# A change to a kernel

A Trainium2 kernel in raw Bass. Each change is traced through the code before it is run; then its result is given, and at the end why.

## The inputs

From the reference program:

~~~python
kernel_name = 'mk_early_fusion_d2_tok_img768_r4_3fa488'
~~~

The reference program's inputs, by name, type and shape:

~~~text
x: float32 [16, 1, 224, 224]
txt: float32 [16, 128, 192]
L0_tok_W: float32 [192, 256]
L0_attn_W_A: float32 [192, 12]
L0_attn_W_V: float32 [192, 192]
L0_attn_W_proj: float32 [192, 192]
L0_attn_b_proj: float32 [192]
L0_ffn_in_weight: float32 [768, 192]
L0_ffn_in_bias: float32 [768]
L0_ffn_out_weight: float32 [768, 192]
L1_attn_sc_token: float32 [1, 196, 192]
L1_attn_W_qkv: float32 [192, 576]
L1_attn_W_proj: float32 [192, 192]
L1_attn_b_proj: float32 [192]
L1_ffn_w_router: float32 [4, 192]
L1_ffn_gamma1: float32 [192]
L1_ffn_beta1: float32 [192]
L1_ffn_w1: float32 [1344, 192]
L1_ffn_b1: float32 [1344]
L1_ffn_w2: float32 [384, 960]
L1_ffn_b2: float32 [384]
~~~

## The kernel

This version passes the check below. Parts that the changes do not touch are left out, as marked.

~~~python
import numpy as np
import concourse.bass as bass
from concourse import mybir
from contextlib import ExitStack
B = 16
IMG, TXT, SC = 196, 128, 196
N = IMG + TXT
C = 192
P, T = 108, 3
KC = 96
KP = 128
H, D = 12, 16
NK1 = N + SC
TK1, KT1 = P, 5
LAST1 = NK1 - (KT1 - 1) * TK1
TK2, KT2 = P, T
FH = 768
FT = FH // 128
E, CAP = 4, N // 2
SCK = (128, C - 128)
PAD = 8 * ((CAP + 7) // 8) - CAP
ROUNDS = (CAP + PAD) // 8
NF = N // 2 + 1
FW = 82
SCALE = float(D) ** -0.5
Q_PARTS = (0, 0, 0, 1, 1, 2)
K_PARTS = (0, 1, 2, 0, 1, 0)
GROUPS = 3
NP = 12
EPS4, EPS5 = 1e-5, 1e-6
ORDER_1 = (
    "a ln2_1 m m m s v_0.0 s ln2_3 s s v_0.1 m s m p v_1.0 s recip s",
    "t2_0 m a s t2_1 m m s",
    "m s a s hid0 m hid1 pack2",
    "m hid2 shared hid3 s m s hid4 m m p norm a m",
    "hid5 m s s m proj4_0.0 m den proj4_0.1 s spread0 spread1 proj4_1 s s ln4_0 a s ln4_1 r ln4_2 hx s",
    "out_0.0 m m out_0.1 a m p out_0.2 ln4_3 out_0.3 m out_1.0 m out_1.1",
    "s m s ln3_0 tok.0 s tok.1 m m s hab t4_0 t4_1 ln3_1 s m a m log m s t5_0",
    "exp p m s s ln3_3 t5_1 s m s a",
    "s prob m t3_0 hc m s t3_1 a ln1_0 m qk0 m m qk1 s s qk2 s s ln1_1 p r",
    "s todram s prt a s s",
    "a s t1_0 t1_1 s s ln1_3 zv s",
    "val_0.0 zs val_0.1 s val_1 pack0 zt s m m m dft_0.0 m p pack1 m a m s m dft_0.1 m s m dft_1.0 m m",
    "m dft_1.1 s of s a s",
    "s m s m m a s inv_0.0 s m p s m s m s",
    "inv_0.1 inv_1.0 inv_1.1 s r proj_0.0 proj_0.1 proj_1 xload s ln2_0 a",
)
OFF_1 = {"den": -1, "recip": -1, "spread": -1, "norm": -1, "proj4": -1, "ln4": -1, "hx": -1, "t4": -1, "t5": -1,
         "log": -1, "exp": -1, "prob": -1, "prt": -1, "v": 0, "pack2": 0, "hab": 0,
         "t2": 1, "hid": 1, "out": 1, "hc": 1, "ln3": 1, "t3": 1, "qk": 1, "todram": 1, "pack0": 1, "pack1": 1,
         "tok": 2, "ln1": 2, "t1": 2, "zv": 2, "val": 2, "zs": 2, "zt": 2, "dft": 2, "of": 2, "inv": 2,
         "proj": 2, "ln2_0": 2, "ln2": 1, "xload": 3}
ORDER_2 = (
    "a m m m v_0.0 s m p den m s m pack2 v_0.1 m m s scale0 v_1.0 m scale1",
    "p spread0 s m s m m s s qk0 s spread1 s recip qk1 p r a s s todram qk2",
# ... lines 56 to 65 left out
BY_DVE = ("zt", "inv", "proj", "out", "proj4", "log", "prt", "fin", "qk")
BY_ACT = ("tok", "t1", "zv", "val", "dft", "t2", "hid", "t3", "v", "t4", "t5")
def has(i, lo, hi):
    return not isinstance(i, int) or lo <= i <= hi
def stem(name):
    return name.rstrip("0123456789").rstrip("_") if name[:2] != "ln" else name[:3]
def number(name):
    tail = name[len(name.rstrip("0123456789")):]
    return int(tail) if tail else 0
def base(step):
    return step if step in BY_DVE + BY_ACT else stem(step)
class Signal:
    def __init__(self, sem, per, primed=1, first=0):
        self.sem, self.per, self.primed, self.first, self.passed = sem, per, primed, first, 0
    def at(self, i, n):
        return (i + self.primed) * self.per + n
class Ring:
    def __init__(self, name, banks, uses, signal, first):
        self.banks, self.nb, self.side, self.shared = banks, banks.shape[1], 0, ()
        self.start = {use: u for u, (use, _) in enumerate(uses)}
        self.uses = [who for _, who in uses]
        self.full = signal(name + "_full", len(uses), first=first)
        self.free = {e: signal(f"{name}_free_{e}", self.uses.count(e), first=first) for e in sorted(set(self.uses))}
    def passed(self, n):
        self.full.passed = n
        for e, s in self.free.items():
            s.passed = self.uses[:n].count(e)
    def skip(self, eng, who, i, use):
        u = self.start[use]
        if who == "pe":
            for v in range(u - self.nb, u):
                self.emptied_at(eng, i if v >= 0 else i - 1, v % len(self.uses))
            eng.wait_ge(self.full.sem, self.full.at(i, u))
            eng.sem_inc(self.full.sem, 1)
        elif self.uses[u] == who:
            s = self.free[who]
            eng.wait_ge(s.sem, s.at(i, self.uses[:u].count(who)))
            eng.sem_inc(s.sem, 1)
    def emptied_at(self, eng, i, u):
        s = self.free[self.uses[u]]
        eng.wait_ge(s.sem, s.at(i, self.uses[:u + 1].count(self.uses[u])))
    def filled(self, eng, i, use):
        eng.wait_ge(self.full.sem, self.full.at(i, self.start[use] + 1))
    def emptied(self, eng, i, use):
        self.emptied_at(eng, i, self.start[use])
    def bank(self, eng, i, use):
        u = self.start[use]
        if self.sharing(i):
            self.emptied_at(eng, i if u else i - 1, u - 1 if u else len(self.uses) - 1)
            return self.banks[:, self.side, :]
        if u >= self.nb:
            self.emptied_at(eng, i, u - self.nb)
        else:
            p = len(self.uses) - 1
            while p % self.nb != u % self.nb:
                p -= 1
            self.emptied_at(eng, i - 1, p)
        return self.banks[:, u % self.nb, :]
    def at(self, i, use):
        return self.banks[:, self.side if self.sharing(i) else self.start[use] % self.nb, :]
    def sharing(self, i):
        return isinstance(i, int) and i in self.shared
    def all_emptied(self, eng, i, n):
        for e, s in self.free.items():
            eng.wait_ge(s.sem, s.at(i, self.uses[:n].count(e)))
class Attention:
    def __init__(self, name, kt, rows, halves, values, order, offsets, lin, mps, signal, first):
        self.kt, self.rows, self.halves, self.values, self.offsets = kt, rows, halves, values, offsets
        self.mu = 4 * T if halves == 1 else 6 * T
# ... lines 135 to 187 left out
        self.first = signal(name + "_first", 3)
# ... lines 189 to 192 left out
    def live(self, item, i):
        kind, what, _ = item
        if kind == "p":
            return False
        if kind == "step":
            return what != "shared" and has(i + self.offsets[what if what in self.offsets else base(what)], 0, B - 1)
        return has({"s": i, "a": i - (what == GROUPS * self.kt - 1)}.get(kind, i + (what == 0 or kind == "m" and what[0] == 0)), 0, B - 1)
    def batch(self, i, q):
        return i if q else i + 1
def build(nc, A):
    fp32, bf16, i32 = mybir.dt.float32, mybir.dt.bfloat16, mybir.dt.int32
    ALU, ACT, AX = mybir.AluOpType, mybir.ActivationFunctionType, mybir.AxisListType
    ctx = ExitStack()
    with ctx:
        def sb(name, shape, dt=fp32):
            return ctx.enter_context(nc.sbuf_tensor(name, shape, dt))
        primed = []
        def signal(name, per=1, prime=1, first=0):
            s = Signal(ctx.enter_context(nc.semaphore(name)), per, prime - first, first)
            if per and prime:
                primed.append(s)
            return s
        w_tok = sb("w_tok", [128, 2, C])
        w_a = sb("w_a", [KP, 2, H])
        w_v0 = sb("w_v0", [KP, 2, C])
# ... lines 218 to 230 left out
        ident = sb("ident", [128, 128])
        identb = sb("identb", [128, 128], bf16)
        dft = sb("dft", [KP, T, 2, 2, FW])
# ... lines 234 to 238 left out
        bc = sb("bc", [128, GROUPS, N])
# ... lines 240 to 249 left out
        minus_half = sb("minus_half", [P, 2, T])
        xT1 = sb("xT1", [KP, 2, N])
        xT2 = sb("xT2", [KP, 2, N])
        xS = sb("xS", [KP, 2, NK1])
# ... lines 254 to 260 left out
        of = sb("of", [KP, 2, 2, C])
        aT = sb("aT", [KP, 2, N])
# ... lines 263 to 267 left out
        kpack = sb("kpack", [KP, H, NK1], bf16)
        v1 = sb("v1", [KP, KT1, H, 32])
# ... lines 270 to 275 left out
        prob = sb("prob", [128, NP, N])
        av = sb("av", [128, GROUPS, N])
        ha = sb("ha", [P, T, C])
        hc = sb("hc", [P, T, C])
        hab = sb("hab", [P, T, C])
# ... lines 281 to 288 left out
        hx = sb("hx", [P, T, C])
        yA = sb("yA", [KP, 2, N])
# ... lines 291 to 304 left out
        lin = ctx.enter_context(nc.psum_tensor("lin", [128, 2, 512], fp32))
        mps = ctx.enter_context(nc.psum_tensor("mps", [128, 3, 512], fp32))
        sps = ctx.enter_context(nc.psum_tensor("sps", [128, 2, 512], fp32))
        aps = ctx.enter_context(nc.psum_tensor("aps", [128, 512], fp32))
        def dram(name, shape, dt=fp32):
            return nc.dram_tensor(name, shape, dt, kind="Internal").ap()
# ... lines 311 to 318 left out
        one = Attention("own_shared", KT1, TK1, 2, v1, ORDER_1, OFF_1, lin, mps, signal, -2)
        two = Attention("own", KT2, TK2, 1, v1, ORDER_2, OFF_2, lin, mps, signal, -1)
        front, moe = one.lin, two.lin
        front.side, front.shared = 0, (B - 1, B)
        moe.side, moe.shared = 1, (-1, 0)
        PICKED = (range(B // 2 + 1, B - 1), range(1, 6))
# ... lines 325 to 358 left out
        def iteration(eng, who, i, att, quad, sums, maxima, rows, step):
            for n, entry in enumerate(att.items):
                first, last = (isinstance(i, int) and i == k for k in (att.first_pass, B))
                if not (first and n < att.begin or last and n >= att.end):
                    item(eng, who, i, att, quad, sums, maxima, rows, step, entry)
        def woven(i):
            def held(entry):
                kind, what, _ = entry
                if i == B - 1:
                    return kind == "m" and what[0] == 0 and ("r", 2, 0) not in passed
                return kind == "a" and what == two.kt - 1 and not any(x[1] == "proj4_1" for x in passed)
# ... lines 370 to 379 left out
        def turn(eng, run_one, run_two, start=None):
            for i in (B - 1, B):
                if start:
                    start()
                for att, entry in woven(i):
                    if att is one:
                        run_one(i, entry)
                    else:
                        run_two(i - B, entry)
        def first_loop(eng, run, after):
            for i in range(-2, 1):
                run(i)
                after.get(i, nothing)()
            with eng.Fori(1, PICKED[0][0]) as i:
                run(i)
            after.get(PICKED[0][0] - 1, nothing)()
            for i in range(PICKED[0][0], B - 1):
                run(i)
                after.get(i, nothing)()
        def second_loop(eng, run, after):
            for i in PICKED[1]:
                run(i)
                after.get(i, nothing)()
            with eng.Fori(PICKED[1][-1] + 1, B - 2) as i:
                run(i)
            for i in range(B - 2, B + 1):
                run(i)
        def nothing(*_):
            pass
        def comes_first(att, j):
            return att is two and isinstance(j, int) and j == 0
        loads_first, loads, setup_dve, setup_pe, setup_act, setup_pool, sc_first, sc_rest, sc_mid, sc_pieces, sc_scr, sc_pack = (
            signal(n, 0) for n in ("loads_first", "loads", "setup_dve", "setup_pe", "setup_act", "setup_pool", "sc_first",
                                   "sc_rest", "sc_mid", "sc_pieces", "sc_scr", "sc_pack"))
        x_in = signal("x_in", 48, prime=0)
        hab_ready = signal("hab_ready", 16)
        hc_ready = signal("hc_ready", 16)
        ln1_done = signal("ln1_done")
        ln2_done = signal("ln2_done")
        ln3_done = signal("ln3_done")
        ln4_done = signal("ln4_done", 2)
        spread_known = [signal(f"ln{n + 1}_spread") for n in range(4)]
        root_known = [signal(f"ln{n + 1}_root") for n in range(4)]
# ... lines 423 to 438 left out
        tail_in = signal("tail_in", 32)
        yT_ready = signal("yT_ready", 2)
        fin_ready = signal("fin_ready")
        stored = signal("stored", 16)
        held = signal("held")
        dve_link = signal("dve_link", 0)
        gate_pe, gate_pool, gate_sp = signal("gate_pe", 0), signal("gate_pool", 0), signal("gate_sp", 0)
        MEMSETS_POOL, SETUP_POOL, SETUP_DVE = 13, 17, 9
        block = ctx.enter_context(nc.Block())
        FIRST = [(w_tok, A["w_tok"]), (ident, A["ident"]), (w_a, A["w_a"]), (w_v0, A["w_v0"]), (dft, A["dft"]),
                 (idft, A["idft"]), (w_p0, A["w_p0"])]
        LOADS = [
            (w_in, A["w_in"]), (b_in, A["b_in"]), (w_qkv, A["w_qkv"]), (w_out, A["w_out"]),
            (w_r, A["w_r"]), (gamma, A["gamma"]), (beta, A["beta"]), (w_p1, A["w_p1"]), (w_1, A["w_1"]),
            (cum, A["cum"]), (cum8, A["cum8"])]
        HALF = B * E // 2
        NFIRST, NLOAD = len(FIRST), len(LOADS) + 6
        w_2s = prob[:, 0:6, 0:C]
        w_2as = prob[:, 6:9, 0:C]
        def tiles2(bank):
            return bank.rearrange("p (t c) -> p t c", t=2)[:, :, 0:C]
        @block.sync
        def _(sp):
            for s in primed:
                sp.sem_inc(s.sem, s.at(s.first, 0) + s.passed)
            for dst, src in FIRST:
                sp.dma_start(dst.ap(), src).then_inc(loads_first.sem, 16)
            for dst, src in LOADS[:4]:
                sp.dma_start(dst.ap(), src).then_inc(loads.sem, 16)
            sp.dma_start(xS[0:KC, :, N:NK1], A["sc"]).then_inc(loads.sem, 16)
            for dst, src in LOADS[4:]:
                sp.dma_start(dst.ap(), src).then_inc(loads.sem, 16)
            sp.dma_start(w_2[:, :, :], A["w_2"][:, 0]).then_inc(loads.sem, 16)
            sp.dma_start(w_2s, A["w_2"][:, 1]).then_inc(loads.sem, 16)
            sp.dma_start(w_2a[:, :, :], A["w_2a"][0]).then_inc(loads.sem, 16)
            sp.dma_start(w_2as, A["w_2a"][1]).then_inc(loads.sem, 16)
            sp.dma_start(b_2[:, :, :], A["b_2"].partition_broadcast(P)).then_inc(loads.sem, 16)
            def shared_keys():
                sp.wait_ge(setup_pool.sem, MEMSETS_POOL)
                sp.wait_ge(sc_pieces.sem, 2)
                for m in range(2):
                    sp.dma_start(scr_k[:, 128 * m:128 * m + SCK[m], 0:SC].rearrange("s p n -> p s n"),
                                 piece[0:SCK[m], m, :, 0:SC]).then_inc(sc_scr.sem, 16)
                sp.wait_ge(sc_scr.sem, 32)
                for r, s in enumerate(K_PARTS):
                    sp.dma_start(kpack[r * D:(r + 1) * D, :, N:NK1],
                                 scr_k[s, :, 0:SC].rearrange("(d h) n -> d h n", d=D)).then_inc(sc_pack.sem, 16)
                sp.wait_ge(sc_pack.sem, 16 * 6)
            def to_dram(att, j):
                sp.wait_ge(att.pack_in[-1].sem, att.pack_in[-1].at(j - 1, 64))
# ... lines 489 to 499 left out
            def pack(att, j, q):
                sp.wait_ge(att.scr_in.sem, att.scr_in.at(j, 128))
                sp.sem_inc(gate_sp.sem)
                sp.wait_ge(att.exped.sem, att.exped.at(j - 1, 4 * att.kt * (q + 1)))
                if comes_first(att, j):
                    sp.wait_ge(one.exped.sem, one.exped.at(B - 1, 4 * KT1 * (q + 1)))
                sp.dma_start(qpack[0:6 * D, 4 * q:4 * q + 4, 0:N],
                             scr_q.rearrange("s (d h) n -> (s d) h n", d=D)[:, 4 * q:4 * q + 4, :]).then_inc(att.pack_in[q].sem, 16)
                for r, n in ((0, 3), (3, 2), (5, 1)):
                    sp.dma_start(kpack[r * D:(r + n) * D, 4 * q:4 * q + 4, 0:N],
                                 scr_k[0:n].rearrange("s (d h) n -> (s d) h n", d=D)[:, 4 * q:4 * q + 4, :]
                                 ).then_inc(att.pack_in[q].sem, 16)
            def denominators(att, name, k, j):
# ... lines 513 to 524 left out
                else:
# ... lines 526 to 529 left out
                    for hd in range(4):
                        n = 32 if hd == 0 and att is one else D
                        sp.dma_start(bc[32 * hd:32 * hd + n, :, :], rec_d[hd].partition_broadcast(n)).then_inc(att.bc_in.sem, 16)
            def first_step(name, k, c, what, j, i):
                if name == "shared":
# ... lines 535 to 541 left out
                elif name == "hc":
                    front.emptied(sp, i, "out_1")
                    sp.wait_ge(hab_ready.sem, hab_ready.at(j - 1, 16))
                    sp.dma_start(hc[:, :, :], h[:, :, :]).then_inc(hc_ready.sem, 16)
                elif name == "hab":
                    front.emptied(sp, i, "proj4_1")
                    sp.wait_ge(hc_ready.sem, hc_ready.at(j, 16))
                    sp.dma_start(hab[:, :, :], hc[:, :, :]).then_inc(hab_ready.sem, 16)
                elif name == "hx":
                    sp.wait_ge(hx_ready.sem, hx_ready.at(j, 1))
                    sp.dma_start(hx_d[j], hx[:, :, :]).then_inc(spilled.sem, 16)
                elif name == "prt":
                    front.emptied(sp, i, "prt")
                    sp.sem_inc(gate_sp.sem)
                    sp.dma_start(pr_d[bass.ds(j * E, E), :], prT[:, :]).then_inc(spilled.sem, 16)
                elif name == "t5" and k == 1:
                    front.emptied(sp, i, "t5_1")
                    sp.dma_start(y_d[j], yA[:, :, :]).then_inc(spilled.sem, 16)
            def counts(j):
                for k, a, b, e in ((0, 0, 24, 0), (0, 24, 48, 1), (0, 48, 96, 2), (1, 0, 96, 3), (1, 96, 97, 0)):
                    sp.dma_start(cntb[a:b, k, :], cnt_d[j, e].partition_broadcast(b - a)).then_inc(moe_in.sem, 16)
            def fetch_picks(k):
                sp.wait_ge(spilled.sem, spilled.at(B // 2 * (k + 1) - 1, 48))
                sp.dma_start(pall[HALF * k:HALF * (k + 1), :], pr_d[HALF * k:HALF * (k + 1), :]).then_inc(picks_in.sem, 16)
            def store_picks(k):
                sp.wait_ge(picked.sem, 4 * k + 3)
                sp.dma_start(cnt_d.rearrange("b e n -> (b e) n")[HALF * k:HALF * (k + 1), :],
                             cntall[HALF * k:HALF * (k + 1), :]).then_inc(picks_out.sem, 16)
                sp.wait_ge(picked.sem, 4 * k + 4)
                sp.dma_start(gm_d[:, :, B * 4 * k:B * 4 * (k + 1)], gmall[:, :, B * 4 * k:B * 4 * (k + 1)]).then_inc(picks_out.sem, 16)
                sp.wait_ge(picks_out.sem, 32 * (k + 1))
            def begin_second():
                store_picks(0)
                sp.dma_start(yB[:, :, :], y_d[0]).then_inc(moe_in.sem, 16)
                counts(0)
# ... lines 577 to 599 left out
            second_loop(sp, lambda i: iteration(sp, "sp", i, two, *none, second_step), {PICKED[1][-1]: lambda: store_picks(1)})
            sp.wait_ge(stored.sem, stored.at(B - 1, 16))
        @block.gpsimd
        def _(pool):
            def load_x(j):
                pool.dma_start(pT[:, :, :], A["x"][j]).then_inc(x_in.sem, 16)
                pool.dma_start(hin[IMG - P:P, 1, :], A["txt"][j, 0:2 * P - IMG, :]).then_inc(x_in.sem, 16)
                pool.dma_start(hin[:, 2, :], A["txt"][j, 2 * P - IMG:TXT, :]).then_inc(x_in.sem, 16)
            load_x(0)
            for n, (x, value) in enumerate(((of[64:KP, :, :, :], 0.0), (aT[KC:KP, :, :], 0.0), (aT[KC:KC + 1, :, :], 1.0),
                                            (xS[KC:KP, :, :], 0.0), (v1[:, :, :, :], 0.0),
                                            (kpack[KC:KP, :, :], 0.0), (yA[KC:KP, :, :], 0.0),
                                            (v1[:, 0:KT1 - 1, :, D:D + 1], 1.0), (v1[0:LAST1, KT1 - 1, :, D:D + 1], 1.0),
                                            (kpack[6 * D:6 * D + 3, :, :], 1.0), (yA[KC:KC + 1, :, :], 1.0),
                                            (bc[:, :, :], 1.0), (minus_half[:, :, :], -0.5))):
                if n:
                    pool.wait_ge(setup_pool.sem, n)
                nc.gpsimd.memset(x, value).then_inc(setup_pool.sem, 1)
            pool.wait_ge(setup_pool.sem, MEMSETS_POOL)
            def shared_pieces():
                for m, p in enumerate(SCK):
                    pool.wait_ge(sc_rest.sem, m + 1)
                    nc.gpsimd.tensor_copy(piece[0:p, m, 1, 0:SC], rest[0:p, m, 0:SC]).then_inc(sc_mid.sem, 1)
                    pool.wait_ge(sc_mid.sem, m + 1)
                    nc.gpsimd.tensor_tensor(piece[0:p, m, 2, 0:SC], rest[0:p, m, 0:SC], piece[0:p, m, 1, 0:SC],
                                            ALU.subtract).then_inc(sc_pieces.sem, 1)
            def both_layers():
                pool.wait_ge(loads.sem, 16 * NLOAD)
                nc.gpsimd.tensor_tensor(w_2[:, :, :], w_2[:, :, :], w_2s, ALU.add).then_inc(setup_pool.sem, 1)
                nc.gpsimd.tensor_tensor(w_2a[:, :, :], w_2a[:, :, :], w_2as, ALU.add).then_inc(setup_pool.sem, 1)
                nc.gpsimd.tensor_tensor(b_2[:, 0], b_2[:, 0], b_2[:, 1], ALU.add).then_inc(setup_pool.sem, 1)
                pool.wait_ge(setup_pool.sem, SETUP_POOL - 1)
                nc.gpsimd.memset(prob[KC:KP, :, :], 0.0).then_inc(setup_pool.sem, 1)
                pool.wait_ge(setup_pool.sem, SETUP_POOL)
            def parts(att, ring, j, i, m):
                ring.emptied(pool, i, f"qk{m}")
                pool.wait_ge(att.scr_in.sem, att.scr_in.at(j, 0))
                if comes_first(att, j):
                    pool.wait_ge(one.scr_in.sem, one.scr_in.at(B - 1, 128))
                pool.sem_inc(gate_pool.sem)
                nc.gpsimd.tensor_copy(piece[:, m, 1, :], rest[:, m, :]).then_inc(att.second.sem, 1)
                pool.wait_ge(att.second.sem, att.second.at(j, m + 1))
                nc.gpsimd.tensor_tensor(piece[:, m, 2, :], rest[:, m, :], piece[:, m, 1, :],
                                        ALU.subtract).then_inc(att.third.sem, 1)
            def reciprocal_roots(n, j):
                pool.wait_ge(spread_known[n].sem, spread_known[n].at(j, 1))
                pool.sem_inc(gate_pool.sem)
                nc.gpsimd.tensor_scalar(vars4[:, n, 0], mean[n][:, :, 1], EPS4, None, ALU.add).then_inc(vars_known[n].sem, 1)
                if n == 3:
                    nc.gpsimd.tensor_scalar(vars4[:, n, 1], mean[n][:, :, 1], 1.0 + EPS5, EPS4 * EPS5, ALU.mult,
                                            ALU.add).then_inc(vars_known[n].sem, 1)
                w = 2 if n == 3 else 1
                pool.wait_ge(vars_known[n].sem, vars_known[n].at(j, w))
                nc.gpsimd.tensor_tensor(root[n][:, 0:w, :], vars4[:, n, 0:w, :], minus_half[:, 0:w, :],
                                        ALU.pow).then_inc(root_known[n].sem, 1)
            def first_step(name, k, c, what, j, i):
                if name == "shared":
                    shared_pieces()
                    both_layers()
                elif name in ("ln1", "ln2", "ln3", "ln4"):
                    if k == 1:
                        reciprocal_roots(number(name) - 1, j)
                elif name == "xload":
                    front.filled(pool, i, "tok")
                    pool.wait_ge(ln1_done.sem, ln1_done.at(j - 1, 1))
                    front.emptied(pool, i, "proj_1")
                    pool.sem_inc(gate_pool.sem)
                    load_x(j)
                elif name == "hx":
                    pool.wait_ge(ln4_done.sem, ln4_done.at(j, 1))
                    pool.wait_ge(spilled.sem, spilled.at(j, 0))
                    nc.gpsimd.tensor_tensor(hx[:, :, :], ha[:, :, :], xna[:, :, :], ALU.add).then_inc(hx_ready.sem, 1)
                elif name == "qk":
                    parts(one, front, j, i, k)
            def second_step(name, k, c, what, j, i):
                if name == "qk":
                    parts(two, moe, j, i, k)
                elif name == "hold":
                    moe.emptied(pool, i - 1, "out_1")
                    if comes_first(two, j):
                        pool.wait_ge(hab_ready.sem, hab_ready.at(B - 1, 16))
                    pool.wait_ge(fin_ready.sem, fin_ready.at(j - 1, 1))
                    pool.sem_inc(gate_pool.sem)
                    nc.gpsimd.tensor_copy(acc2[:, :, :], acc[:, :, :]).then_inc(held.sem, 1)
            none = (nothing,) * 4
            first_loop(pool, lambda i: iteration(pool, "pool", i, one, *none, first_step), {})
            turn(pool, lambda i, x: item(pool, "pool", i, one, *none, first_step, x), lambda i, x: item(pool, "pool", i, two, *none, second_step, x))
            second_loop(pool, lambda i: iteration(pool, "pool", i, two, *none, second_step), {})
            pool.wait_ge(x_in.sem, x_in.at(B - 1, 48))
        @block.scalar
        def _(act):
            def shared_keys():
                for m, p in enumerate(SCK):
                    act.wait_ge(setup_pe.sem, m + 1)
                    nc.scalar.copy(piece[0:p, m, 0, 0:SC], mps[0:p, m, 0:SC]).then_inc(sc_first.sem, 1)
                act.wait_ge(setup_pool.sem, MEMSETS_POOL)
                for m, p in enumerate((TK1, LAST1)):
                    act.wait_ge(setup_pe.sem, m + 3)
                    nc.scalar.copy(v1[0:p, KT1 - 2 + m, :, 0:D],
                                   sps[0:p, m, 0:C].rearrange("p (h d) -> p h d", d=D)).then_inc(setup_act.sem, 1)
            def transposed(ring, i, what, dst, k):
                ring.filled(act, i, what)
                nc.scalar.copy(dst[0:KC, k, 0:N], ring.at(i, what)[0:KC, 0:N]).then_inc(ring.free["act"].sem, 1)
            def hidden(ring, i, what, f, bias):
                ring.filled(act, i, what)
                nc.scalar.activation(g[:, f, :], ring.at(i, what)[:, 0:N], ACT.Gelu,
                                     bias=b_in[:, f:f + 1] if bias else 0.0).then_inc(ring.free["act"].sem, 1)
            def first_parts(att, ring, j, i, what, m):
                ring.filled(act, i, what)
                if att is one and isinstance(j, int) and j == 0:
                    act.wait_ge(sc_scr.sem, 32)
                if comes_first(att, j):
                    act.wait_ge(one.scr_in.sem, one.scr_in.at(B - 1, 128))
                act.wait_ge(att.scr_in.sem, att.scr_in.at(j, 0))
                nc.scalar.copy(piece[:, m, 0, :], ring.at(i, what)[:, 0:N]).then_inc(att.first.sem, 1)
            def values(att, ring, j, i, what, k):
                act.wait_ge(att.summed.sem, att.summed.at(j, 0))
                if comes_first(att, j):
                    act.wait_ge(one.summed.sem, one.summed.at(B - 1, one.units))
                ring.filled(act, i, what)
                for s in range(2 - k):
                    done = nc.scalar.copy(att.values[0:att.rows, 2 * k + s, :, 0:D],
                                          tiles2(ring.at(i, what))[0:att.rows, s, :].rearrange("p (h d) -> p h d", d=D))
                done.then_inc(ring.free["act"].sem, 1)
            def by_two(ring, i, what, k, dst):
                tiles = slice(0, 2) if k == 0 else slice(2, 3)
                ring.filled(act, i, what)
                nc.scalar.copy(dst[0:P, tiles, 0:C], tiles2(ring.at(i, what))[0:P, 0:2 - k]).then_inc(ring.free["act"].sem, 1)
            def first_step(name, k, c, what, j, i):
                if name == "shared":
# ... lines 730 to 736 left out
                    b = tiles2(front.at(i, "tok"))
# ... lines 738 to 775 left out
            def second_step(name, k, c, what, j, i):
                if c != two.parts[what] - 1:
                    return
                if name == "hid":
                    moe.filled(act, i, "out_1")
                    if comes_first(two, j):
                        front.filled(act, B - 2, "out_1")
                    hidden(moe, i, what, k, False)
                elif name == "qk":
                    first_parts(two, moe, j, i, what, k)
                elif name == "v":
                    values(two, moe, j, i, what, k)
            def quad(att, i, n):
                if att is one and isinstance(i, int) and i == 0 and n == 0:
                    act.wait_ge(setup_pool.sem, SETUP_POOL)
                if comes_first(att, i) and n == 0:
                    act.wait_ge(one.summed.sem, one.summed.at(B - 1, one.units))
                act.wait_ge(att.scored.sem, att.scored.at(i, n + 1))
                act.wait_ge(att.summed.sem, att.summed.at(i, n - NP + 1))
                rows = att.tile[n // 4 % att.kt]
                nc.scalar.activation(prob[0:rows, n % NP, :], sps[0:rows, n % 2, 0:N], ACT.Exp,
                                     scale=SCALE).then_inc(att.exped.sem, 1)
            def sums(att, j, i, slot):
                if slot % att.kt == att.kt - 1:
                    q = slot // att.kt
                    act.wait_ge(att.summed.sem, att.summed.at(j, 4 * (slot + 1)))
                    if q == 0 and att is one:
                        att.lin.emptied(act, i, "proj4_1")
                    elif q == 0:
                        act.wait_ge(att.normed.sem, att.normed.at(i - 1, 1))
                        if comes_first(att, j):
                            front.emptied(act, B, "proj4_1")
                    nc.scalar.copy(av[:, q, :], aps[:, 0:N]).then_inc(att.copied.sem, 1)
            def rows(att, i, q):
                att.mps.filled(act, i, ("r", q))
                act.wait_ge(att.rows_in.sem, att.rows_in.at(att.batch(i, q), 16 * q))
                if q == 0 and comes_first(att, att.batch(i, q)):
                    act.wait_ge(one.rows_in.sem, one.rows_in.at(B - 1, 16 * GROUPS))
                nc.scalar.copy(mT[:, :], att.mps.at(i, ("r", q))[0:12, 0:N // 2].bitcast(bf16)).then_inc(att.mps.free["act"].sem, 1)
                att.mps.emptied(act, i, ("r", q))
                act.dma_start(qpack[6 * D:6 * D + 3, 4 * q:4 * q + 4, :], mT[:, :]).then_inc(att.rows_in.sem, 16)
            first_loop(act, lambda i: iteration(act, "act", i, one, quad, sums, nothing, rows, first_step),
                       {-2: lambda: act.wait_ge(loads.sem, 16 * NLOAD)})
            turn(act, lambda i, x: item(act, "act", i, one, quad, sums, nothing, rows, first_step, x),
                 lambda i, x: item(act, "act", i, two, quad, sums, nothing, rows, second_step, x))
            second_loop(act, lambda i: iteration(act, "act", i, two, quad, sums, nothing, rows, second_step), {})
        @block.vector
        def _(dve):
            for x in (xT1[KC:KP, :, :], vz[KC:KP, :, :], xT2[KC:KP, :, :], qpack[KC:KP, :, :], cntb[:, :, :],
                      selall[:, :], gateall[:, :], work[:, :]):
                nc.vector.memset(x, 0.0).then_inc(setup_dve.sem, 1)
            dve.wait_ge(setup_dve.sem, SETUP_DVE - 1)
            def shared_keys():
                dve.wait_ge(loads_first.sem, 16 * NFIRST)
                nc.vector.tensor_copy(identb[:, :], ident[:, :]).then_inc(setup_dve.sem, 1)
                for m, p in enumerate(SCK):
                    dve.wait_ge(sc_first.sem, m + 1)
                    nc.vector.tensor_tensor(rest[0:p, m, 0:SC], mps[0:p, m, 0:SC], piece[0:p, m, 0, 0:SC],
                                            ALU.subtract).then_inc(sc_rest.sem, 1)
            links = [0]
            def link(ins):
                links[0] += 1
                ins.then_inc(dve_link.sem, 1)
                dve.wait_ge(dve_link.sem, links[0])
            def restart():
                links[0] = 0
                dve.sem_clear(dve_link.sem)
            def statistics(src):
                for t in range(T):
                    done = nc.vector.bn_stats(st[:, t, :], src[:, t, :])
                link(done)
            def variances(n):
                for t in range(T):
                    done = nc.vector.bn_aggr(mean[n][:, t, :], st[:, t, :])
                done.then_inc(spread_known[n].sem, 1)
            def normalised(src, dst, n, scales):
                for t in range(T):
                    done = nc.vector.tensor_scalar(dst[:, t, :], src[:, t, :], mean[n][:, t, 0:1], scales[:, t:t + 1],
                                                   ALU.subtract, ALU.mult)
                return done
            def layernorm(step, j, n, src, dst, signals):
                if step == 0:
                    statistics(src)
                elif step == 1:
                    variances(n)
                else:
                    dve.wait_ge(root_known[n].sem, root_known[n].at(j, 1))
                    normalised(src, dst, n, root[n][:, 0]).then_inc(signals.sem, 1)
            def residual(ring, i, what, k, dst, add):
                ring.filled(dve, i, what)
                t = slice(0, 2) if k == 0 else slice(2, 3)
                nc.vector.tensor_tensor(dst[:, t, :], tiles2(ring.at(i, what))[0:P, 0:2 - k, :], add[:, t, :],
                                        ALU.add).then_inc(ring.free["dve"].sem, 1)
            def rests(att, ring, j, i, what, m):
                ring.filled(dve, i, what)
                dve.wait_ge(att.first.sem, att.first.at(j, m + 1))
                if att is one and isinstance(j, int) and j == 0:
                    dve.wait_ge(sc_pieces.sem, 2)
                if comes_first(att, j):
                    dve.wait_ge(one.third.sem, one.third.at(B - 1, 3))
                dve.wait_ge(att.third.sem, att.third.at(j - 1, m + 1))
                nc.vector.tensor_tensor(rest[:, m, :], ring.at(i, what)[:, 0:N], piece[:, m, 0, :],
                                        ALU.subtract).then_inc(ring.free["dve"].sem, 1)
            def invert(att, j):
                dve.wait_ge(att.den_in.sem, att.den_in.at(j, 16))
                dve.wait_ge(att.rec_out.sem, att.rec_out.at(j - 1, 16))
                if comes_first(att, j):
                    dve.wait_ge(one.rec_out.sem, one.rec_out.at(B - 1, 16))
                nc.vector.reciprocal(drec[:, :], dsm[:, :]).then_inc(att.inverted.sem, 1)
            def normalise(att, j, nav):
                dve.wait_ge(att.bc_in.sem, att.bc_in.at(j, 64))
                for x, q0, q1 in nav:
                    done = nc.vector.tensor_tensor(x, av[:, q0:q1, :], bc[:, q0:q1, :], ALU.mult)
                done.then_inc(att.normed.sem, 1)
# ... lines 890 to 904 left out
            def first_step(name, k, c, what, j, i):
# ... lines 906 to 928 left out
                    nc.vector.tensor_reduce(nmz[:, 0:1], front.at(i, "zv")[0:H, 0:N], AX.X, ALU.max,
                                            negate=True).then_inc(nmz_ready.sem, 1)
# ... lines 931 to 937 left out
                    nc.vector.tensor_copy(vz[0:P, :, C:C + H], front.at(i, "zt")[0:P, 0:T * H]
                                          .rearrange("p (t h) -> p t h", t=T)).then_inc(free, 1)
                elif name == "of":
                    front.emptied(dve, i, "dft_1")
                    def times(dst, part, other):
                        return nc.vector.tensor_tensor(
                            dst.rearrange("p f (h d) -> p f h d", d=D),
                            vf[:, part, :, 0:C].rearrange("p f (h d) -> p f h d", d=D),
                            vf[:, other, :, C:C + H].rearrange("p f (h a) -> p f h a", a=1).broadcast_to([FW, 2, H, D]),
                            ALU.mult)
# ... lines 948 to 1004 left out
                elif name == "prt":
                    front.filled(dve, i, "prt")
                    dve.wait_ge(spilled.sem, spilled.at(j, 0))
                    nc.vector.tensor_copy(prT[:, :], front.at(i, "prt")[0:E, 0:N]).then_inc(free, 1)
            def counts_out(k):
                half, cols = slice(HALF * k, HALF * (k + 1)), slice(B * 4 * k, B * 4 * (k + 1))
                assert turns[k] >= 2 * ROUNDS
                dve.wait_ge(pick_step.sem, (2 * ROUNDS + 1) * (k + 1))
                nc.vector.tensor_scalar(selall[half, :], work[half, 0:N], 0.0, None, ALU.is_lt).then_inc(picked.sem, 1)
                dve.wait_ge(picked.sem, 4 * k + 1)
                nc.vector.tensor_tensor(gateall[half, :], selall[half, :], pall[half, :], ALU.mult).then_inc(picked.sem, 1)
                dve.wait_ge(pick_sums.sem, 2 * k + 1)
                nc.vector.tensor_copy(cntall[half, :], lin[half, 0, 0:N]).then_inc(picked.sem, 1)
                dve.wait_ge(pick_sums.sem, 2 * k + 2)
                nc.vector.tensor_copy(gmall[:, :, cols], lin[0:P, 1, 0:T * B * 8].rearrange("p (t k) -> p t k", t=T)[:, :, cols]
                                      ).then_inc(picked.sem, 1)
            def maxima(att, i, q, n):
# ... lines 1022 to 1026 left out
                else:
                    hd, t = divmod(n - n // 3 if att.halves == 2 else n, T)
                    dst, src = mxh[:, hd, t:t + 1], bank[:, 0:N]
                nc.vector.tensor_reduce(dst, src, AX.X, ALU.max, negate=True).then_inc(att.mps.free["dve"].sem, 1)
                if n != att.mu - 1:
                    return
# ... lines 1033 to 1077 left out
            def run_one(i):
                restart()
                iteration(dve, "dve", i, one, nothing, nothing, maxima, nothing, first_step)
            def run_two(i):
                restart()
                iteration(dve, "dve", i, two, nothing, nothing, maxima, nothing, second_step)
            first_loop(dve, run_one, {PICKED[0][-1]: lambda: counts_out(0)})
            turn(dve, lambda i, x: item(dve, "dve", i, one, nothing, nothing, maxima, nothing, first_step, x),
                 lambda i, x: item(dve, "dve", i, two, nothing, nothing, maxima, nothing, second_step, x), restart)
            second_loop(dve, run_two, {PICKED[1][-1]: lambda: counts_out(1)})
        @block.tensor
        def _(pe):
            mm = nc.tensor.matmul
            pe.wait_ge(loads_first.sem, 16 * NFIRST)
            pe.wait_ge(setup_dve.sem, SETUP_DVE - 1)
            pe.wait_ge(setup_pool.sem, 3)
            def weights_in():
                pe.wait_ge(loads.sem, 16 * NLOAD)
                pe.wait_ge(setup_pool.sem, MEMSETS_POOL)
            def shared_keys():
                for m, p in enumerate(SCK):
                    for k in range(2):
                        done = mm(mps[0:p, m, 0:SC], w_qkv[:, k, C + m * 128:C + m * 128 + p], xS[:, k, N:NK1],
                                  start=k == 0, stop=k == 1)
                    done.then_inc(setup_pe.sem, 1)
                for m, p in enumerate((TK1, LAST1)):
                    for k in range(2):
                        done = mm(sps[0:p, m, 0:C], xS[:, k, N + m * TK1:N + m * TK1 + p], w_qkv[:, k, 2 * C:],
                                  start=k == 0, stop=k == 1)
                    done.then_inc(setup_pe.sem, 1)
            def shared_in():
                pe.wait_ge(setup_dve.sem, SETUP_DVE)
                pe.wait_ge(setup_act.sem, 2)
                pe.wait_ge(sc_rest.sem, 2)
                pe.wait_ge(sc_pack.sem, 16 * 6)
            def transposes(ring, i, what, k, src):
                b = ring.bank(pe, i, what)
                for t in range(T):
                    done = nc.tensor.transpose(b[0:KC, t * P:(t + 1) * P],
                                               src[:, t, k * KC:(k + 1) * KC], ident[0:P, 0:P])
                done.then_inc(ring.full.sem, 1)
            def by_token(ring, i, what, t, acts, weights, rows, last):
                b = ring.bank(pe, i, what) if t % 2 == 0 else ring.at(i, what)
                for k, (x, w) in enumerate(zip(acts, weights)):
                    done = mm(tiles2(b)[0:rows, t % 2, :], x[:, t * rows:(t + 1) * rows], w,
                              start=k == 0, stop=k == len(acts) - 1)
                if last:
                    done.then_inc(ring.full.sem, 1)
            def by_token_half(ring, i, what, t, half, acts, weights, last):
                b = ring.bank(pe, i, what) if t % 2 == 0 and half == 0 else ring.at(i, what)
                for k in range(3 * half, 3 * half + 3):
                    done = mm(tiles2(b)[0:P, t % 2, :], acts[k][:, t * P:(t + 1) * P], weights[k],
                              start=k == 0, stop=k == 5)
                if last:
                    done.then_inc(ring.full.sem, 1)
            def by_channel(ring, i, what, m, x, w, c0, size):
                b = ring.bank(pe, i, what)
                c = c0 + m * size
                for k in range(2):
                    done = mm(b[0:size, 0:N], w[:, k, c:c + size], x[:, k, 0:N], start=k == 0, stop=k == 1)
                done.then_inc(ring.full.sem, 1)
            def quad(att, i, n):
# ... lines 1140 to 1142 left out
                if n == 0 and att is one and isinstance(i, int) and i == 0:
                    pe.wait_ge(setup_pool.sem, SETUP_POOL)
                if n == 0 and comes_first(att, i):
                    pe.wait_ge(one.exped.sem, one.exped.at(B - 1, one.units))
# ... lines 1147 to 1184 left out
            def rows(att, i, q):
                bank = att.mps.bank(pe, i, ("r", q))
                pe.wait_ge(att.maxed.sem, att.maxed.at(att.batch(i, q), q + 1))
                pe.sem_inc(gate_pe.sem)
                for t in range(T):
                    done = nc.tensor.transpose(bank[0:12, t * (P // 2):(t + 1) * (P // 2)].bitcast(bf16),
                                               mp[:, t].rearrange("p s h -> p (s h)"), identb[0:P, 0:P])
                done.then_inc(att.mps.full.sem, 1)
            def pair(x, w, c0=0):
                return [x[:, k, :] for k in range(2)], [w[:, k, c0:] for k in range(2)]
            def first_step(name, k, c, what, j, i):
# ... lines 1196 to 1204 left out
                    for f in range(2):
                        done = mm(tiles2(b)[0:n, c, :], pT[:, f, c * P:c * P + n], w_tok[:, f, :],
                                  start=f == 0, stop=f == 1)
                    if last:
                        done.then_inc(front.full.sem, 1)
                elif name == "t1":
                    pe.wait_ge(ln1_done.sem, ln1_done.at(j, 1))
                    transposes(front, i, what, k, xn1)
                elif name == "zv":
                    front.emptied(pe, i, "t1_1")
                    b = front.bank(pe, i, what)
                    for f in range(2):
                        done = mm(b[0:H, 0:N], w_a[:, f, :], xT1[:, f, :], start=f == 0, stop=f == 1)
                    done.then_inc(front.full.sem, 1)
                elif name == "val":
                    front.emptied(pe, i, "t1_1")
                    by_token(front, i, what, 2 * k + c, *pair(xT1, w_v0), P, last)
                elif name == "zt":
                    b = front.bank(pe, i, what)
# ... lines 1224 to 1310 left out
            def pick_products(k):
                (moe if k else front).all_emptied(pe, PICKED[k][-1], None)
                pe.wait_ge(picked.sem, 4 * k + 1)
                mm(lin[0:B * E, 0, 0:N], cum[:, :], selall[:, :], start=True, stop=True).then_inc(pick_sums.sem, 1)
                pe.wait_ge(picked.sem, 4 * k + 2)
                for t in range(T):
                    done = mm(lin[0:P, 1, t * B * 8:(t + 1) * B * 8], gateall[:, t * P:(t + 1) * P], cum8[:, :], start=True, stop=True)
                done.then_inc(pick_sums.sem, 1)
                pe.wait_ge(picked.sem, 4 * k + 4)
# ... lines 1320 to 1328 left out
def kernel(**inputs):
# ... lines 1330 to 1334 left out
    def rows(w, r):
        return w.reshape(-1, r, w.shape[1]).transpose(1, 0, 2)
    def padded(w, axis=0):
        pad = [(0, 0)] * w.ndim
        pad[axis] = (0, KP - w.shape[axis])
        return _np.pad(w, pad)
    def by_heads(w):
        w = _np.pad(w.reshape(GROUPS, 4, D, C), ((0, 0), (0, 0), (0, 32 - D), (0, 0)))
        return w.reshape(GROUPS, 128, C).transpose(1, 0, 2)
    def with_bias(w, b, p, k):
        w = w.copy()
        w[p, k] = b
        return w
# ... lines 1348 to 1351 left out
    both = _np.stack([_np.cos(ang) * live, _np.sin(ang) * live * ((k % (N // 2)) != 0)[:, None]])
    weight = _np.where((k % (N // 2)) == 0, 1.0, 2.0)[:, None]
    dft = both.reshape(2, 2, FW, T, P).transpose(4, 3, 0, 1, 2)
# ... lines 1355 to 1391 left out
    for name, v in arrays.items():
        v = _np.ascontiguousarray(v)
        ins[f"in_{name}"] = v
        aps[name] = nc.dram_tensor(f"in_{name}", v.shape, _mybir.dt.from_np(v.dtype), kind="ExternalInput").ap()
    aps["out"] = nc.dram_tensor("out_0", (B, N, C), _mybir.dt.float32, kind="ExternalOutput").ap()
# ... lines 1397 to 1400 left out
~~~

## The check

Each version is built for the chip and then run in the instruction-level simulator with its race detector on. The run must end, and the outputs must be finite and agree with the reference within bounds. A version can fail by a data race, a semaphore race, a deadlock, NaN or inf, wrong values, a read of memory that it has not written, or a refusal by the build. The simulator fills memory that was never written with NaN and refuses most reads of bytes that still belong to an earlier tile. The race detector takes semaphore waits and drains, with what follows from them, as order. Queue order serves between TensorE's matmuls and transposes, except in the row-tile case below; on another engine it does not order a compute instruction's write after an earlier compute instruction's read, whatever the distance. It also counts as data races, when nothing orders them, two engines on one PSUM bank and 32-partition quadrant, reads included; two matmuls from different row tiles of one tiling mode into one bank and quadrant; and two Pool instructions in which different Q7 cores both read or both write the same 16 partitions, the cores being counted from each operand's start partition. A wait on an engine's compute instruction covers its earlier compute instructions. Most reads of SBUF or PSUM bytes last written under another tensor's name are refused, padding included.

## Change 1, to the kernel above

~~~diff
--- before.py
+++ after.py
@@ -29,21 +29,21 @@
 NP = 12
 EPS4, EPS5 = 1e-5, 1e-6
 ORDER_1 = (
-    "a ln2_1 m m m s v_0.0 s ln2_3 s s v_0.1 m s m p v_1.0 s recip s",
-    "t2_0 m a s t2_1 m m s",
-    "m s a s hid0 m hid1 pack2",
-    "m hid2 shared hid3 s m s hid4 m m p norm a m",
-    "hid5 m s s m proj4_0.0 m den proj4_0.1 s spread0 spread1 proj4_1 s s ln4_0 a s ln4_1 r ln4_2 hx s",
-    "out_0.0 m m out_0.1 a m p out_0.2 ln4_3 out_0.3 m out_1.0 m out_1.1",
-    "s m s ln3_0 tok.0 s tok.1 m m s hab t4_0 t4_1 ln3_1 s m a m log m s t5_0",
-    "exp p m s s ln3_3 t5_1 s m s a",
-    "s prob m t3_0 hc m s t3_1 a ln1_0 m qk0 m m qk1 s s qk2 s s ln1_1 p r",
-    "s todram s prt a s s",
-    "a s t1_0 t1_1 s s ln1_3 zv s",
-    "val_0.0 zs val_0.1 s val_1 pack0 zt s m m m dft_0.0 m p pack1 m a m s m dft_0.1 m s m dft_1.0 m m",
-    "m dft_1.1 s of s a s",
-    "s m s m m a s inv_0.0 s m p s m s m s",
-    "inv_0.1 inv_1.0 inv_1.1 s r proj_0.0 proj_0.1 proj_1 xload s ln2_0 a",
+    "den ln2_1 m m m spread0 a s s v_0.0",
+    "m s m s m p s v_0.1 s ln2_3 recip m m v_1.0 s s t2_0 a pack2 s",
+    "s a m s t2_1 s m m m s shared hid0 hid1",
+    "m m hid2 p hid3 hid4 hid5 norm m s m a s",
+    "m spread1 proj4_0.0 proj4_0.1 m proj4_1 s out_0.0 ln4_0 s out_0.1 out_0.2 ln4_1 s out_0.3 ln4_2 a s s r",
+    "m out_1.0 p m m m out_1.1 ln4_3 m a t4_0 ln3_0 t4_1 m s m s tok.0",
+    "ln3_1 m s tok.1 m m s t5_0 ln3_3 hab m s a",
+    "hc t5_1 log p s exp m m t3_0 t3_1 m prob hx s s m m qk0 m ln1_0 s qk1 s qk2 m s s a s ln1_1 todram s prt s s s p",
+    "r a s",
+    "a s s t1_0 t1_1 ln1_3",
+    "a",
+    "s zv s val_0.0 val_0.1 zs s val_1 m s m s zt m m m s dft_0.0 m p s m dft_0.1 m m s m dft_1.0 m m m s dft_1.1 m a",
+    "of pack0 s s a m s s m",
+    "m s a s inv_0.0 m p s",
+    "s pack1 inv_0.1 s inv_1.0 inv_1.1 r a s proj_0.0 xload proj_0.1 proj_1 ln2_0 s",
 )
 OFF_1 = {"den": -1, "recip": -1, "spread": -1, "norm": -1, "proj4": -1, "ln4": -1, "hx": -1, "t4": -1, "t5": -1,
          "log": -1, "exp": -1, "prob": -1, "prt": -1, "v": 0, "pack2": 0, "hab": 0,
@@ -408,8 +408,8 @@
             pass
         def comes_first(att, j):
             return att is two and isinstance(j, int) and j == 0
-        loads_first, loads, setup_dve, setup_pe, setup_act, setup_pool, sc_first, sc_rest, sc_mid, sc_pieces, sc_scr, sc_pack = (
-            signal(n, 0) for n in ("loads_first", "loads", "setup_dve", "setup_pe", "setup_act", "setup_pool", "sc_first",
+        loads_tok, loads_first, loads, setup_dve, setup_pe, setup_act, setup_pool, sc_first, sc_rest, sc_mid, sc_pieces, sc_scr, sc_pack = (
+            signal(n, 0) for n in ("loads_tok", "loads_first", "loads", "setup_dve", "setup_pe", "setup_act", "setup_pool", "sc_first",
                                    "sc_rest", "sc_mid", "sc_pieces", "sc_scr", "sc_pack"))
         x_in = signal("x_in", 48, prime=0)
         hab_ready = signal("hab_ready", 16)
@@ -445,7 +445,8 @@
         gate_pe, gate_pool, gate_sp = signal("gate_pe", 0), signal("gate_pool", 0), signal("gate_sp", 0)
         MEMSETS_POOL, SETUP_POOL, SETUP_DVE = 13, 17, 9
         block = ctx.enter_context(nc.Block())
-        FIRST = [(w_tok, A["w_tok"]), (ident, A["ident"]), (w_a, A["w_a"]), (w_v0, A["w_v0"]), (dft, A["dft"]),
+        TOKENS = [(w_tok, A["w_tok"]), (ident, A["ident"])]
+        FIRST = [(w_a, A["w_a"]), (w_v0, A["w_v0"]), (dft, A["dft"]),
                  (idft, A["idft"]), (w_p0, A["w_p0"])]
         LOADS = [
             (w_in, A["w_in"]), (b_in, A["b_in"]), (w_qkv, A["w_qkv"]), (w_out, A["w_out"]),
@@ -459,8 +460,8 @@
             return bank.rearrange("p (t c) -> p t c", t=2)[:, :, 0:C]
         @block.sync
         def _(sp):
-            for s in primed:
-                sp.sem_inc(s.sem, s.at(s.first, 0) + s.passed)
+            for dst, src in TOKENS:
+                sp.dma_start(dst.ap(), src).then_inc(loads_tok.sem, 16)
             for dst, src in FIRST:
                 sp.dma_start(dst.ap(), src).then_inc(loads_first.sem, 16)
             for dst, src in LOADS[:4]:
@@ -606,16 +607,18 @@
                 pool.dma_start(hin[IMG - P:P, 1, :], A["txt"][j, 0:2 * P - IMG, :]).then_inc(x_in.sem, 16)
                 pool.dma_start(hin[:, 2, :], A["txt"][j, 2 * P - IMG:TXT, :]).then_inc(x_in.sem, 16)
             load_x(0)
-            for n, (x, value) in enumerate(((of[64:KP, :, :, :], 0.0), (aT[KC:KP, :, :], 0.0), (aT[KC:KC + 1, :, :], 1.0),
-                                            (xS[KC:KP, :, :], 0.0), (v1[:, :, :, :], 0.0),
-                                            (kpack[KC:KP, :, :], 0.0), (yA[KC:KP, :, :], 0.0),
-                                            (v1[:, 0:KT1 - 1, :, D:D + 1], 1.0), (v1[0:LAST1, KT1 - 1, :, D:D + 1], 1.0),
-                                            (kpack[6 * D:6 * D + 3, :, :], 1.0), (yA[KC:KC + 1, :, :], 1.0),
-                                            (bc[:, :, :], 1.0), (minus_half[:, :, :], -0.5))):
-                if n:
-                    pool.wait_ge(setup_pool.sem, n)
-                nc.gpsimd.memset(x, value).then_inc(setup_pool.sem, 1)
-            pool.wait_ge(setup_pool.sem, MEMSETS_POOL)
+            FEW = ((of[64:KP, :, :, :], 0.0), (aT[KC:KP, :, :], 0.0), (aT[KC:KC + 1, :, :], 1.0), (minus_half[:, :, :], -0.5))
+            REST = ((xS[KC:KP, :, :], 0.0), (v1[:, :, :, :], 0.0), (kpack[KC:KP, :, :], 0.0), (yA[KC:KP, :, :], 0.0),
+                    (v1[:, 0:KT1 - 1, :, D:D + 1], 1.0), (v1[0:LAST1, KT1 - 1, :, D:D + 1], 1.0),
+                    (kpack[6 * D:6 * D + 3, :, :], 1.0), (yA[KC:KC + 1, :, :], 1.0), (bc[:, :, :], 1.0))
+            def memsets(sets, done):
+                for n, (x, value) in enumerate(sets):
+                    if n + done:
+                        pool.wait_ge(setup_pool.sem, n + done)
+                    nc.gpsimd.memset(x, value).then_inc(setup_pool.sem, 1)
+                pool.wait_ge(setup_pool.sem, done + len(sets))
+            memsets(FEW, 0)
+            assert len(FEW) + len(REST) == MEMSETS_POOL
             def shared_pieces():
                 for m, p in enumerate(SCK):
                     pool.wait_ge(sc_rest.sem, m + 1)
@@ -659,6 +662,9 @@
                 elif name in ("ln1", "ln2", "ln3", "ln4"):
                     if k == 1:
                         reciprocal_roots(number(name) - 1, j)
+                        if name == "ln1" and isinstance(i, int) and i == -2:
+                            pool.wait_ge(root_known[0].sem, root_known[0].at(j, 1))
+                            memsets(REST, len(FEW))
                 elif name == "xload":
                     front.filled(pool, i, "tok")
                     pool.wait_ge(ln1_done.sem, ln1_done.at(j - 1, 1))
@@ -688,6 +694,8 @@
             pool.wait_ge(x_in.sem, x_in.at(B - 1, 48))
         @block.scalar
         def _(act):
+            for s in primed:
+                act.sem_inc(s.sem, s.at(s.first, 0) + s.passed)
             def shared_keys():
                 for m, p in enumerate(SCK):
                     act.wait_ge(setup_pe.sem, m + 1)
@@ -826,7 +834,7 @@
                 nc.vector.memset(x, 0.0).then_inc(setup_dve.sem, 1)
             dve.wait_ge(setup_dve.sem, SETUP_DVE - 1)
             def shared_keys():
-                dve.wait_ge(loads_first.sem, 16 * NFIRST)
+                dve.wait_ge(loads_tok.sem, 16 * len(TOKENS))
                 nc.vector.tensor_copy(identb[:, :], ident[:, :]).then_inc(setup_dve.sem, 1)
                 for m, p in enumerate(SCK):
                     dve.wait_ge(sc_first.sem, m + 1)
@@ -1088,7 +1096,7 @@
         @block.tensor
         def _(pe):
             mm = nc.tensor.matmul
-            pe.wait_ge(loads_first.sem, 16 * NFIRST)
+            pe.wait_ge(loads_tok.sem, 16 * len(TOKENS))
             pe.wait_ge(setup_dve.sem, SETUP_DVE - 1)
             pe.wait_ge(setup_pool.sem, 3)
             def weights_in():
@@ -1211,6 +1219,8 @@
                     pe.wait_ge(ln1_done.sem, ln1_done.at(j, 1))
                     transposes(front, i, what, k, xn1)
                 elif name == "zv":
+                    if isinstance(i, int) and i == -2:
+                        pe.wait_ge(loads_first.sem, 16 * NFIRST)
                     front.emptied(pe, i, "t1_1")
                     b = front.bank(pe, i, what)
                     for f in range(2):
~~~

### Trace

Step 1. Inventory, in the diff's order.
- ORDER_1: every engine's program order in the first attention changes (rings front and mps, all step signals).
- New semaphore `loads_tok`. TOKENS takes w_tok and ident; FIRST keeps w_a, w_v0, dft, idft, w_p0, so NFIRST is 5.
- Priming of all signals moves from sync to scalar.
- Pool memsets split into FEW (of, aT twice, minus_half) and REST (xS, v1, kpack, yA, bc and the ones rows).
- REST runs after `ln1_1` at i == -2.
- DVE `shared_keys` and the PE start wait on `loads_tok`. PE `zv` waits on `loads_first` at i == -2.

Step 2. Are the weights in before use? At i == -2 the live steps are those with offset 2, plus xload. PE's tok reads w_tok and t1 reads ident, both covered by `loads_tok` >= 32. zv reads w_a behind `pe.wait_ge(loads_first.sem, 16 * NFIRST)`, 80, which is exactly five DMAs. val, dft, inv and proj come later in PE order in the new rows 12 to 15, and zt needs only ident. identb reads ident behind 32. That is in order.

Step 3. Memsets. PE waits `setup_pool` >= 3, and the first three entries of FEW are the same three as before. minus_half is fourth, and `pool.wait_ge(setup_pool.sem, done + len(sets))` waits for 4 before the pow reads it. REST counts from 4 to 13; 4 + 9 = 13 equals MEMSETS_POOL. Each REST memset waits for its predecessor, so writes by different Q7 cores are ordered. The wait `root_known[0].at(0, 1)` is 2: one prime plus Pool's own pow. It can be met.

Step 4. Who could touch REST's buffers early? SP's shared copy waits for 13. ACT's v1 copy waits for 13. PE's `weights_in` waits for 13. qk has offset 1, so its first batch is at i == -1, and Pool has passed `ln1_1` of -2 by then. bc is written by DMA only for j >= 0 at offset -1, after SP's wait in `shared_keys`. These close.

Step 5. Priming from scalar. Can a DMA completion stand in for a missing prime on a semaphore SP fills? The first hc waits `hab_ready.at(-1, 16)`, itself the primed value. to_dram waits on the primed `pack_in`. The t5 and hx DMAs sit behind ring or hx_ready thresholds that include the prime. ACT issues its primes before any of its work, and the first pass needs ACT for tok. No printed wait is met by a substitute.

Step 6. hx now follows t5_1. Pool waits `spilled.at(j, 0)`, 48 per batch, while SP may already have issued t5_1's +16 of batch j. Could that +16 replace the +16 of prt of j-1? It could not if ACT's t5 copy into yA, which must not overwrite a DMA still reading yA, waits for the same value. That ACT line is left out, so this is not decided. The printed prt wait on DVE already has this form with later increments in flight.

Step 7. hab and hc. New order: proj4_1 (row 5), hab (row 7), hc (row 8). hab j=i waits hc_ready of i; hc j=i+1 waits hab_ready of i. The cycle is unbroken.

Step 8. xload now stands before proj_0.1. Pool waits there for `proj_1` to be emptied. PE's proj_0.1 and proj_1 and DVE's residual need nothing from Pool in between; ln2_0 follows. No cycle.

Step 9. den and spread0 now lead the pass. SP blocks on the last sums and then on recip. DVE reaches recip after m units of the group packed in the previous pass and after ln2_3, which Pool serves. norm waits for 64 of `bc_in`, and SP reaches spread1 after pack2 and shared. pack2 waits for `scr_in` of batch i, whose todram was issued in the previous pass, and for exps of i-1. No loop appears in the printed lines.

Step 10. pack0 now comes after fourteen group-0 m units. PE would block on group-0 packing while SP waits for `exped.at(i, 20)`. The s units before that point number 2+7+4+2+5 = 20 by row 5 and 40 by row 10. SP reaches pack0 without PE's later work. pack1 needs 40, also met.

Step 11. Do the unit counts still fit? Old ORDER_1:
- s is 7+2+2+2+7+0+6+4+6+4+4+4+3+7+2 = 60.
- m is 5+3+2+5+3 = 18 before the first r, 5+6+2+5 = 18 before the second, and 11+1+6 = 18 before the third. The total is 54.
- That equals GROUPS times `mu = 6 * T` = 3 * 18.

New order:
- s is 2+7+4+2+5+2+3+12+1+2+0+9+4+3+4 = 60, as needed.
- a is one per row over fifteen rows, 15 = GROUPS * KT1.
- m in rows 1 to 5: "m m m" 3; "m s m s m ... m m" 5; "s a m s t2_1 s m m m" 4; "m m ... m m s m" 5; "m ... m proj4_1" 2. That is 19.
- Rows 6 to 8 give 7+4+7 = 18. Rows 12 to 14 give 14+2+2 = 18.
- The total is 55.

Step 12. Recount of the first group, token by token. Row 2 has m at tokens 1, 3, 5, 12 and 13. Row 3 has m at 3, 7, 8 and 9. Row 4 has m at 1, 2, 9, 10 and 12. Row 5 has m at 1 and 5. With row 1's three, the sum is 19 again. The other two groups keep exactly 18 and the old order has 18 in all three, so this is one unit too many.

Step 13. What would a 55th unit do? `maxima` ends a group at `n != att.mu - 1`, that is n = 17. A nineteenth unit has n = 18, and `divmod(n - n // 3, T)` gives hd = 4 when a group holds heads 0 to 3. A flat count would give group index 3, which no `pack_in` of three groups holds. Either reading stops in Python while the kernel is being built. How `Attention.__init__` turns tokens into units is left out, so a tolerant parse is not excluded.

Step 14. Weighing. Load splitting, deferred memsets and priming all close on printed lines. The riskiest of these accesses is v1 and kpack after the late memsets, closed by the waits for MEMSETS_POOL. The spilled count is only possible as a fault. The surplus m in ORDER_1 would be met first, before anything runs. The forecast is that the build refuses the kernel over the unit count, with real doubt because the parser is unseen.

Verdict before the run: the build refuses it (chance of passing: 46 in 100).

### Result

The version passed the check. It also gave the right result on a Trainium2 chip.

## Why change 1 passed

A near version failed with a data race:

~~~text
RaceCondition: Serialization hazard (Pool instruction with Q7 core 6 writing SBUF partitions 96-111 then Pool instruction with Q7 core 0 writing SBUF partitions 96-111): the earlier instruction is Pool instruction #14 and engine Pool is only synchronized with Pool instructions through #13 when the current instruction issues; two Q7 cores both reading, or both writing, the same 16 SBUF partitions at the same time can corrupt data and hang the Pool engine (seen on trn2 hardware). Make the Pool engine wait for the earlier instruction's completion before it issues the current one.
Earlier instruction:
[cut]
~~~

From that version to this one (the hunks that bear on the fault; one other is left out):

~~~diff
--- before.py
+++ after.py
@@ -664,4 +664,5 @@
                         reciprocal_roots(number(name) - 1, j)
                         if name == "ln1" and isinstance(i, int) and i == -2:
+                            pool.wait_ge(root_known[0].sem, root_known[0].at(j, 1))
                             memsets(REST, len(FEW))
                 elif name == "xload":
~~~

The easiest place to break is the first of the late memsets. At i == -2 the Pool engine issues the `ALU.pow` that writes `root[0]`, then `memsets(REST, len(FEW))`, whose first target is `xS[KC:KP, :, :]`. The pow starts at partition 0 and spans P = 108, so core 6 writes 96 upward. The memset starts at KC = 96, so its core 0 writes 96-111.

The memset's own wait, `setup_pool` >= 4, is met by FEW and says nothing of the pow. The `vars_known` wait covers only what comes before the pow, not the pow itself.

The line that closes this is `pool.wait_ge(root_known[0].sem, root_known[0].at(j, 1))`, value 2: the prime plus the pow's increment. The near version lacked it, and its message reports core 6 then core 0 writing 96-111, with Pool synchronized only through #13. Instruction #14 is likely that pow.

The deciding rule is the message's: two Q7 cores may not both write the same 16 partitions unordered. The Trainium skill's GPSIMD page adds that consecutive Pool instructions are no barrier between cores. In the kernel before the change, all thirteen memsets were chained and awaited before any layernorm step.

The group counts also hold: `m` is 18, 18 and 18. The chip run gave the right result.

The trace in hindsight. The forecast was wrong. Step 12 set the refusal: it put `m` at tokens 1, 2, 9, 10 and 12 of row 4. The row reads "m m hid2 p hid3 hid4 hid5 norm m s m a s", with `m` at 1, 2, 9 and 11. The row gives 4 and the group 3+5+4+4+2 = 18. Step 11 carried the same 5, quoting "m m s m" for a tail that reads "m s m". Its totals of 19 and 55 are therefore false, and step 13 builds on them. The recount repeated the error instead of copying out the row.

Step 3 looked at the `root_known` wait but asked only whether it "can be met", and spoke of order only among the memsets. It never set the pow's 108 partitions beside a memset starting at 96, which the printed lines allow.

Step 6's possible `spilled` fault was left undecided. The passing version keeps the `hx` order and no race was reported; the ACT line that decides it is not printed.

To carry over. When Pool memsets starting at a partition such as 96 are moved behind another Pool instruction, check for a wait that covers that instruction, or a drain, mapping cores from each operand's start partition. A count that contradicts a constant should be redone from the row written out in full before it carries a verdict.
